# A change to a kernel

A Trainium2 kernel in raw Bass. Each change is traced through the code before it is run; then its result is given, and at the end why.

## The inputs

The reference program's inputs, by name, type and shape:

~~~text
x: float32 [4, 1024, 256]
ctx_2048: float32 [4, 64, 512]
L0_attn_w_qkva: float32 [256, 768]
L0_attn_gamma: float32 [256]
L0_xattn_Wq: float32 [256, 1024]
L0_xattn_Wkv: float32 [512, 2048]
L0_xattn_null_kv: float32 [2, 64]
L0_xattn_Wout: float32 [1024, 256]
L0_xattn_ln_scale: float32 [256]
L0_xattn_ln_bias: float32 [256]
L0_ffn_w_gate: float32 [1024, 256]
L0_ffn_w_up: float32 [1024, 256]
L0_ffn_w_down: float32 [256, 1024]
~~~

## The kernel

This version passes the check below. Parts that the changes do not touch are left out, as marked.

~~~python
from contextlib import ExitStack
import concourse.bass as bass
from concourse import mybir
F32 = mybir.dt.float32
F32R = mybir.dt.float32r
BF16 = mybir.dt.bfloat16
I16 = mybir.dt.int16
ALU = mybir.AluOpType
ACT = mybir.ActivationFunctionType
AX = mybir.AxisListType
P = 128
MAGIC = 12582912.0
QMAX = 127.0
CLIP = 1e-5
def decoder_layer(nc, x, ctx_in, w_qkva, gamma, Wq, Wkv, null_kv, Wout, ln_scale, ln_bias,
                  w_gate, w_up, w_down, out):
    B, N, D = x.shape
    MK, CTX = ctx_in.shape[1:]
    INNER = Wq.shape[1]
    DH = null_kv.shape[1]
    H = INNER // DH
# ... lines 22 to 24 left out
    KD = D // P
    GT = 4
    GN = GT * P
    NG = T // GT
    HC = INNER // P
    J = MK + 1
    HB = H // 2
    CC = CTX // P
    FC = FI // P
    BM = B * MK
    assert (KD, GT, DH, MK, H, N // GN) == (2, 4, 64, 64, 16, 2) and BM == 256 and HB * MK == 512
    x_t = x.rearrange("b n d -> (b n) d").rearrange("(t p) d -> p t d", p=P)
    out_t = out.rearrange("b n d -> (b n) d").rearrange("(t p) d -> p t d", p=P)
    with ExitStack() as stack:
# ... lines 39 to 45 left out
        def banks(b, n):
            return psum[:, b:b + n, :]
        xs = sbuf("xs", [P, T, D])
# ... lines 49 to 58 left out
        expo = sbuf("expo", [P, 2 * GT])
        wscale = sbuf("wscale", [P, 4])
        rstd2 = sbuf("rstd2", [P, T])
# ... lines 62 to 74 left out
        ve2 = sbuf("ve2", [P, GT])
# ... lines 76 to 93 left out
        with ExitStack() as early:
            region_w = early.enter_context(nc.sbuf_tensor("region_w", [P, KD * B * H * MK], F32))
            region_a = early.enter_context(nc.sbuf_tensor("region_a", [P, GT * D + 4 * KD * GN], F32))
            w1hi = early.enter_context(nc.sbuf_tensor("w1hi", [P, KD, 3 * D], F32R))
            w1lo = early.enter_context(nc.sbuf_tensor("w1lo", [P, KD, 3 * D], F32R))
            xT1hi = early.enter_context(nc.sbuf_tensor("xT1hi", [P, 2, KD, GN], F32R))
            xT1lo = early.enter_context(nc.sbuf_tensor("xT1lo", [P, 2, KD, GN], F32R))
            region_b = early.enter_context(nc.sbuf_tensor("region_b", [P, 2048 + 9216], F32))
# ... lines 102 to 106 left out
        region_d = sbuf("region_d", [P, 9216])
# ... lines 108 to 115 left out
        a = carve(region_a, [("xn", GD), ("hid", 2 * KD * GN), ("y", 2 * KD * GN)])
# ... lines 117 to 123 left out
        f = carve(region_b, [("wq", KD * INNER), ("wout", HC * D), ("ctx", 2 * CTX),
                             ("wv", CC * INNER), ("ctxT", CC * BM),
                             ("kvT", 4 * BM)])
        wq_raw = f["wq"].rearrange("p (k n) -> p k n", k=KD)
        wout = f["wout"].rearrange("p (c n) -> p c n", c=HC)
        ctx_raw = f["ctx"].rearrange("p (r n) -> p r n", r=2)
        wv = f["wv"].rearrange("p (k n) -> p k n", k=CC)
        ctxT = f["ctxT"].rearrange("p (k n) -> p k n", k=CC)
        xT1hi_flat = xT1hi[:, :, :, :].rearrange("p r k n -> p (r k n)")
        xT1lo_flat = xT1lo[:, :, :, :].rearrange("p r k n -> p (r k n)")
        ctxThi = xT1hi_flat[:, 0:CC * BM].rearrange("p (k n) -> p k n", k=CC)
        kvwhi = xT1hi_flat[:, CC * BM:].rearrange("p (r k n) -> p r k n", r=2, k=CC)
        kvwlo = xT1lo_flat[:, 0:CC * BM].rearrange("p (r k n) -> p r k n", r=2, k=CC)
# ... lines 137 to 145 stand in the diff
        def slot_of(h):
            return h - h % 4 + 2 * (h % 2) + (h % 4) // 2
        vw_flat = VW[:, :, :, :].rearrange("p b c n -> p (b c n)")
        wk = vw_flat[:, 0:CC * INNER].rearrange("p (k n) -> p k n", k=CC)
        wqT = vw_flat[:, CC * INNER:CC * INNER + HC * D].rearrange("p (c n) -> p c n", c=HC)
        xn1 = [a["xn"].rearrange("p (t d) -> p t d", t=GT),
               vw_flat[:, B * HC * D - GD:].rearrange("p (t d) -> p t d", t=GT)]
        WN = FI * D // P
        raw = [region_w[:, i * WN:(i + 1) * WN] for i in range(3)]
        at = 3 * WN
        tern = [region_w[:, at:at + WN // 2].bitcast(BF16), region_w[:, at + WN // 2:at + WN].bitcast(BF16),
                vw_flat[:, CC * INNER + HC * D:CC * INNER + HC * D + WN // 2].bitcast(BF16)]
        s = carve(region_d, [("y", 2 * D), ("z", 2 * D), ("nT", 2 * D // 2), ("nh", FI // 2), ("free", D),
                             ("xn", 4 * D), ("e", 2 * H * J), ("nhT", FI // 2), ("gap", 480),
                             ("p", 2 * H * MK), ("pT", HC * P)])
        xn2 = s["xn"].rearrange("p (r d) -> p r d", r=4)
# ... lines 162 to 168 left out
        nh_end = s["xn"][:, 0:FI // 2].bitcast(BF16)
        nhT3 = [r["nhT"].bitcast(BF16).rearrange("p (k n) -> p k n", k=FC) for r in (s, c)]
        nq3 = c["nq"].bitcast(I16)
# ... lines 172 to 177 left out
        wout_loaded = sem("wout_loaded")
        ctx_loaded = sem("ctx_loaded")
        wk_loaded = sem("wk_loaded")
        wv_loaded = sem("wv_loaded")
# ... lines 182 to 208 left out
        y_merged = sem("y_merged")
        x1_done = sem("x1_done")
        st2_done = sem("st2_done")
        mv2_done = sem("mv2_done")
        ve2_done = sem("ve2_done")
        rstd2_done = sem("rstd2_done")
        nmr2_done = sem("nmr2_done")
# ... lines 216 to 221 left out
        wqT_psum = sem("wqT_psum")
        wqT0_ready = sem("wqT0_ready")
        wqT1_ready = sem("wqT1_ready")
        nulls_negated = sem("nulls_negated")
# ... lines 226 to 245 left out
        tern_ready = sem("tern_ready")
        wT_ready = [sem(f"wT_ready{i}") for i in range(3)]
        xn2_ready = sem("xn2_ready")
# ... lines 249 to 304 left out
        def positive(value):
            return not isinstance(value, int) or value > 0
        def registers(eng, *values):
            return [value if isinstance(value, int) else eng.to_reg(value) for value in values]
        def exists(n, count):
            return not isinstance(n, int) or 0 <= n < count
        def upto(n, count):
            return min(n, count) if isinstance(n, int) else n
        def filling(n):
            return isinstance(n, int) and 0 <= n < 5
        late_pairs = VW[:, :, HC // 2:, :].rearrange("p b c n -> p b (c n)")
        wsum = VW[:, B - 1, HC - 1, :]
        def e_of(t):
            return late_pairs[:, 2 * t:2 * t + 2, 0:HB * J] if t < 2 else \
                e2[:, t % 2, :].rearrange("p (r n) -> p r n", r=2)
        def p_of(t):
            return p2[:, 1 - t % 2, :]
        def score_bank(t):
            return 6 if t < 2 else 0
        def gate_bank(n):
            return 4 if n < T - 2 else 0
        def nh_of(t):
# ... lines 327 to 334 stand in the diff
            return n >> 1
        def batch(n):
            b = n >> (TB.bit_length() - 1)
            return b if isinstance(b, int) else b.with_bounds(min_val=0, max_val=B - 1)
        def groups(step):
            for g in range(-2, NG + 2):
                step(g, g % 2)
        def steps(step):
            for n in range(T):
                step(n, n % 4)
        block = stack.enter_context(nc.Block())
        @block.sync
        def _(sp):
            def load_by_columns(i, w):
                for k in range(w.shape[1] // P):
                    at = k * w.shape[0]
                    sp.dma_start(raw[i][:, at:at + w.shape[0]].rearrange("p (o c) -> p o c", c=P),
                                 w[:, k * P:(k + 1) * P].rearrange("(o p) c -> p o c", p=P)).then_inc(ffn_loaded[i], 16)
            def weight_T(i, wT):
                sp.wait_ge(tern_ready, i + 1)
                sp.dma_start_transpose(wT[:, :, :].rearrange("p k (o c) -> p (k o) c", c=P), tern[i]).then_inc(wT_ready[i], 16)
            sp.dma_start(xs[:, GT * 0:GT * 1, :], x_t[:, GT * 0:GT * 1, :]).then_inc(x_loaded[0], 16)
            sp.dma_start(w1, w_qkva.rearrange("(k p) n -> p k n", p=P)) \
                .then_inc(w1_loaded, 16)
            sp.dma_start(gcol[:, :], gamma.rearrange("(k p) -> p k", p=P),
                 allow_slow_non_contiguous=True) \
                .then_inc(gcol_loaded, 16)
            sp.dma_start(xs[:, GT * 1:GT * 2, :], x_t[:, GT * 1:GT * 2, :]).then_inc(x_loaded[1], 16)
            sp.dma_start(xs[:, GT * 2:GT * 3, :], x_t[:, GT * 2:GT * 3, :]).then_inc(x_loaded[2], 16)
            load_by_columns(0, w_gate)
            load_by_columns(1, w_up)
            sp.dma_start(xs[:, GT * 3:, :], x_t[:, GT * 3:, :]).then_inc(x_loaded[3], 16)
            load_by_columns(2, w_down)
            sp.dma_start(ctx_raw, ctx_in.rearrange("b m c -> (b m) c").rearrange("(r p) c -> p r c", p=P)) \
                .then_inc(ctx_loaded, 16)
            sp.dma_start(wq_raw, Wq.rearrange("(k p) n -> p k n", p=P)) \
                .then_inc(wq_loaded, 16)
            sp.dma_start(wk, Wkv[:, 0:INNER].rearrange("(k p) n -> p k n", p=P)) \
                .then_inc(wk_loaded, 16)
            for i in range(2):
                sp.dma_start(nulls[0:DH, i:i + 1], null_kv[i].rearrange("(d o) -> d o", o=1)) \
# ... lines 376 to 385 stand in the diff
                .then_inc(ln_loaded, 16)
            def transpose_y(g):
                for plane in range(2):
                    sp.wait_ge(y_split, 2 * (g - WHOLE_Y) + plane + 1)
                    if g > WHOLE_Y:
                        sp.wait_ge(y_merged, 2 * (g - WHOLE_Y))
                    sp.dma_start_transpose(y_planes_T[:, plane, :, :], y_planes[:, plane, :]) \
                        .then_inc(y_plane_T[plane], 16)
            for g in range(WHOLE_Y, NG - 1):
                transpose_y(g)
            weight_T(0, wgT)
# ... lines 397 to 404 stand in the diff
                    sp.wait_ge(down_psum, t - 1)
                sp.dma_start_transpose(nhT3[t % 2], nh_of(t)).then_inc(nhT_ready[t % 2], 16)
            def transpose_z(t):
                sp.wait_ge(n3_ready, t + 1)
                if t > 1:
                    sp.wait_ge(up_psum, t - 1)
                sp.dma_start_transpose(nT3[:, t % 2, :, :], n3[:, t % 2, :]).then_inc(nT_ready[t % 2], 16)
            def store(t):
                sp.wait_ge(x3_done, t + 1)
                sp.dma_start(out_t[:, t, :], xs[:, t, :]).then_inc(stored, 16)
            def stages2_3(n, u4):
                if n == T - 1:
                    transpose_z(n - 3)
# ... lines 418 to 440 left out
            sp.wait_ge(stored, 16 * T)
        @block.gpsimd
        def _(pool):
            pool.memset(expo[:, 0:GT], -0.5).then_inc(consts_set, 1)
            pool.memset(expo[:, GT:2 * GT], 0.5).then_inc(consts_set, 1)
# ... lines 446 to 453 left out
            pool.memset(nvsel[:, :], 0.0).then_inc(nvsel_zero, 1)
            pool.wait_ge(consts_set, 2)
            def rounded(i):
                pool.wait_ge(wrecip_done, 1)
                pool.tensor_scalar(raw[i], raw[i], wrecip[:, (2, 3, 0)[i]:(2, 3, 0)[i] + 1], MAGIC, ALU.mult, ALU.add) \
                    .then_inc(magic_added, 1)
                pool.wait_ge(magic_added, i + 1)
                pool.tensor_scalar(raw[i], raw[i], 1.0, -MAGIC, ALU.mult, ALU.add).then_inc(round_done, 1)
            def split_context():
                pool.wait_ge(q_psum, NG)
                pool.wait_ge(ctxT_ready, 1)
                pool.tensor_copy(ctxThi, ctxT).then_inc(ctxT_hi_ready, 1)
                pool.wait_ge(ctxT_hi_ready, 1)
# ... lines 467 to 489 stand in the diff
                    pool.tensor_tensor(rows, rows, yTs, ALU.add).then_inc(x1_done, 1)
# ... lines 491 to 500 stand in the diff
                        .then_inc(nulls_negated, 1)
                    rounded(0)
                    rounded(1)
                if isinstance(g, int) and g == NG - 1:
                    rounded(2)
            groups(stage1)
            split_kvw(WHOLE)
# ... lines 508 to 513 stand in the diff
            pool.wait_ge(wout_loaded, 16)
            pool.tensor_tensor(wsum, wout[:, 0, :], wout[:, 1, :], ALU.add).then_inc(wout_summed, 1)
            for pair in range(2, HC):
                pool.wait_ge(wout_summed, pair - 1)
                pool.tensor_tensor(wsum, wsum, wout[:, pair, :], ALU.add).then_inc(wout_summed, 1)
            split_kvw(HC + 5)
            def add_output(t):
                v = t % 2
                pool.wait_ge(y2_ready, t + 1)
                pool.tensor_tensor(y2[:, v, :], y2[:, v, :], ls_bc[:, :], ALU.mult).then_inc(y2_scaled, 1)
                pool.wait_ge(y2_scaled, t + 1)
                pool.tensor_tensor(y2[:, v, :], y2[:, v, :], lb_bc[:, :], ALU.add).then_inc(y2_biased, 1)
                pool.wait_ge(y2_biased, t + 1)
                pool.tensor_tensor(xs[:, t, :], xs[:, t, :], y2[:, v, :], ALU.add).then_inc(x2_done, 1)
            def probabilities(t):
# ... lines 529 to 532 left out
                if t < 2:
                    if t == 1:
                        pool.wait_ge(kvw_ready, 2 * HC - WHOLE)
                    for hh in range(2):
                        heads = slice(hh * HB, (hh + 1) * HB)
                        pool.tensor_tensor(p_of(t).rearrange("p (h j) -> p h j", j=MK)[:, heads, :],
                                           e_of(t)[:, hh, :].rearrange("p (h j) -> p h j", j=J)[:, :, 0:MK],
                                           rden[:, v, heads].unsqueeze(2).broadcast_to([P, HB, MK]), ALU.mult) \
                            .then_inc(*((p_ready, 1) if hh == 1 else (p_first, 1)))
                else:
                    e = e2[:, v, :].rearrange("p (h j) -> p h j", j=J)
                    pool.tensor_tensor(p_of(t).rearrange("p (h j) -> p h j", j=MK), e[:, :, 0:MK],
                                       rden[:, v, :].unsqueeze(2).broadcast_to([P, H, MK]), ALU.mult) \
# ... lines 546 to 555 left out
            def deviation4(t):
# ... lines 557 to 560 left out
                pool.tensor_scalar(sc4[:, u, 0:1], mv4[:, u, 1:2], 1e-5, None, ALU.add).then_inc(ve4_done, 1)
                pool.wait_ge(ve4_done, t + 1)
                pool.tensor_tensor(sc4[:, u, 1:2], sc4[:, u, 0:1], expo[:, 0:1], ALU.pow).then_inc(rstd4_done, 1)
                pool.wait_ge(rstd4_done, t + 1)
                pool.tensor_scalar(sc4[:, u, 2:3], mv4[:, u, 0:1], sc4[:, u, 1:2], -1.0, ALU.mult, ALU.mult) \
                    .then_inc(nmr4_done, 1)
            def deviation3(t):
                u = t % 2
                pool.wait_ge(mv3_done, t + 1)
                pool.tensor_scalar(sc3[:, u, 0:1], mv3[:, u, 1:2], 1e-6, None, ALU.add).then_inc(ve3_done, 1)
                pool.wait_ge(ve3_done, t + 1)
                pool.tensor_tensor(sc3[:, u, 1:2], sc3[:, u, 0:1], expo[:, 0:1], ALU.pow).then_inc(rstd3_done, 1)
                pool.wait_ge(rstd3_done, t + 1)
                pool.tensor_scalar(sc3[:, u, 2:3], mv3[:, u, 0:1], sc3[:, u, 1:2], -1.0, ALU.mult, ALU.mult) \
                    .then_inc(nmr3_done, 1)
            def quantise_z(t):
                v = t % 2
                pool.wait_ge(qr_done, t + 1)
                pool.tensor_scalar(z3[:, v, :], z3[:, v, :], qr[:, v, 1:2], MAGIC, ALU.mult, ALU.add) \
# ... lines 580 to 583 left out
                pool.tensor_scalar(n3[:, v, :], z3[:, v, :], 1.0, -MAGIC, ALU.mult, ALU.add).then_inc(n3_ready, 1)
# ... lines 585 to 607 left out
            deviation4(T - 2)
            quantise_z(T - 3)
            deviation3(T - 1)
            cast_h(T - 6)
            add_output(T - 1)
            quantise_z(T - 2)
            deviation4(T - 1)
            cast_h(T - 5)
            quantise_z(T - 1)
            for t in range(T - 4, T - 1):
                cast_h(t)
        @block.scalar
        def _(act):
            act.preload_act_table(ACT.Sigmoid)
# ... lines 622 to 633 stand in the diff
                    act.wait_ge(y1_done, g)
                    for plane in range(2):
                        if g - 1 > WHOLE_Y:
                            act.wait_ge(y_plane_T[plane], 16 * (g - 1 - WHOLE_Y))
                        act.activation(y_planes[:, plane, :], y_plane(v, plane), ACT.Copy).then_inc(y_split, 1)
                if exists(g - 1, WHOLE_Y):
                    act.wait_ge(yT_psum, g)
                    if positive(g - 1):
                        act.wait_ge(x1_done, g - 1)
                    act.activation(yTs, banks(6, 2).rearrange("p b (t d) -> p (b t) d", d=D), ACT.Copy) \
                        .then_inc(yT_copied, 1)
                if exists(g, NG):
                    act.wait_ge(a_psum, g + 1)
                    if positive(2 * g):
# ... lines 648 to 650 left out
                    act.activation(hid[:, u, :, :], banks(2, 2), ACT.Sigmoid).then_inc(sig_ready, 1)
                if exists(g + 1, NG):
# ... lines 653 to 655 left out
                    act.activation(xT1hi[:, v, :, :], banks(0, 2), ACT.Copy).then_inc(xT1_hi, 1)
                if exists(g + 2, NG):
# ... lines 658 to 660 left out
                    for t in range(GT):
                        act.activation(xn1[u][:, t, :], xs[:, (g + 2) * GT + t, :], ACT.Identity,
                                       bias=nmr1[:, u, t:t + 1], scale=r1[:, u, t:t + 1]).then_inc(xn1_done, 1)
                if g in (1, 2, 3):
                    absum_of(g - 1)
                if g in (COPIED + 1, COPIED + 2):
                    merge_y(g - 1)
                if isinstance(g, int) and g == NG - 1:
                    act.wait_ge(ctxT_psum, 1)
                    act.activation(ctxT.rearrange("p k n -> p (k n)"), banks(0, 2).rearrange("p b n -> p (b n)"),
                                   ACT.Copy).then_inc(ctxT_ready, 1)
            act.wait_ge(w1_loaded, 16)
            act.wait_ge(gcol_loaded, 16)
# ... lines 674 to 684 stand in the diff
                    act.wait_ge(fold_psum, i - 3 if i - 4 < HC else HC + (i - 4 - HC) // 2 + 1)
# ... lines 686 to 693 stand in the diff
                for half_ in range(2):
                    at = slot_of(2 * i + half_) * MK
                    act.activation(Mhi[:, :, :, at:at + MK],
                                   bank(2 + 2 * (i % 2) + half_).rearrange("p (k b j) -> p k b j", k=KD, b=B),
                                   ACT.Copy).then_inc(m_hi, 1)
            def put_values_second(q):
                if q == 0:
                    act.wait_ge(wT_ready[2], 16)
                if q == 2:
                    act.wait_ge(p_ready, 2)
                act.wait_ge(fold_psum, HC + q + 1)
                for half_ in range(2):
                    act.activation(VW[:, 2:4, 2 * q + half_, :], bank(3 + 2 * half_).rearrange("p (b n) -> p b n", b=2),
                                   ACT.Copy).then_inc(vw_second, 1)
            def norm2(n, slot):
                act.activation(xn2[:, slot, :], xs[:, n, :], ACT.Identity, bias=nmr2[:, bass.ds(n, 1)],
                               scale=rstd2[:, bass.ds(n, 1)]).then_inc(xn2_ready, 1)
# ... lines 711 to 715 left out
            def xT2_pair(q, r):
# ... lines 717 to 719 left out
                act.activation(xT2hi[:, r, :, :], bank(6).rearrange("p (k n) -> p k n", k=KD), ACT.Copy) \
                    .then_inc(xT2_ready, 1)
            def norm_out(n, v):
# ... lines 723 to 725 left out
                act.activation(y2[:, v, :], bank(7, D), ACT.Identity, bias=sc3[:, v, 2:3],
                               scale=sc3[:, v, 1:2]).then_inc(y2_ready, 1)
            def silu_gate(n, v):
                if n < T - 2:
                    act.preload_act_table(ACT.Silu)
# ... lines 731 to 734 left out
                act.activation(hid3[v], banks(gate_bank(n), 2).rearrange("p b n -> p (b n)"), ACT.Silu,
                               scale=hzw[:, (n - 5) % 4, 2:3]).then_inc(silu_ready, 1)
            def quantise_h(t):
                if t < T - 6:
                    act.wait_ge(qr_done, t + 3)
                else:
                    act.wait_ge(qrh_done, t - (T - 6) + 1)
                if t > 0:
                    act.wait_ge(nh_ready, t)
                act.wait_ge(h_ready, t + 1)
                act.activation(nq3, hid3[t % 2], ACT.Copy, scale=qr[:, t % 2, 0:1]).then_inc(hq_done, 1)
            def norm3(n, v):
                act.wait_ge(nmr4_done, n - 2)
                if positive(n - 4):
# ... lines 749 to 765 stand in the diff
                act.wait_ge(sim_sub, 2 * t + 2)
                e = e_of(t) if t < 2 else e2[:, t % 2, :]
# ... lines 768 to 773 stand in the diff
            put_kvT(HC + 3)
            put_kvT(HC + 4)
            put_values_second(1)
            put_kvT(HC + 5)
            exponential(1)
            put_kvT(HC + 6)
            put_kvT(HC + 7)
            put_values_second(2)
# ... lines 782 to 787 stand in the diff
                u, v = u4 % 2, 1 - u4 % 2
                even = u4 % 2 == 0 and exists(n, T - 4)
                if n == T - 2:
                    act.preload_act_table(ACT.Silu)
                if n == T - 1:
                    silu_gate(n, v)
                if exists(n - 1, T):
                    norm_out(n, v)
                if exists(n, T):
                    act.wait_ge(pT0_psum, n + 1)
                    if positive(n):
                        act.wait_ge(out_psum, n)
                    act.activation(pT[:, 0:HC // 2, :], bank(4).rearrange("p (c n) -> p c n", n=P), ACT.Copy) \
                        .then_inc(pT0_ready, 1)
                    act.wait_ge(pT1_psum, n + 1)
                    act.activation(pT[:, HC // 2:HC, :], bank(5).rearrange("p (c n) -> p c n", n=P), ACT.Copy) \
# ... lines 804 to 834 left out
            act.activation(nhT3[(T - 1) % 2][:, 0:FC // 2, :].rearrange("p k n -> p (k n)"),
                           bank(4).bitcast(BF16)[:, 0:FI // 2], ACT.Copy).then_inc(last_T, 1)
        @block.vector
        def _(dve):
            def ternary(i):
                dve.wait_ge(round_done, i + 1)
                dve.tensor_scalar(tern[i], raw[i], 1.0, -1.0, ALU.min, ALU.max).then_inc(tern_ready, 1)
            def stats2(g):
                dve.wait_ge(x1_done, g + 1)
                for t in range(GT):
                    dve.bn_stats(st2[:, t, :], xs[:, g * GT + t, :]).then_inc(st2_done, 1)
                for t in range(GT):
                    dve.wait_ge(st2_done, GT * g + t + 1)
                    dve.bn_aggr(mv2[:, t, :], st2[:, t, :]).then_inc(mv2_done, 1)
                dve.wait_ge(mv2_done, GT * (g + 1))
                dve.tensor_scalar(ve2[:, :], mv2[:, :, 1], 1e-5, None, ALU.add).then_inc(ve2_done, 1)
            def shift2(g):
                dve.wait_ge(rstd2_done, g + 1)
# ... lines 853 to 858 stand in the diff
                                  ALU.subtract).then_inc(xT1_ready, 1)
            def stage1(g, u):
                v = 1 - u
                if exists(g + 2, NG):
                    dve.wait_ge(x_loaded[min(g + 2, 3) if isinstance(g, int) else 3], 16)
                    for t in range(GT):
                        dve.bn_stats(st1[:, t, :], xs[:, (g + 2) * GT + t, :]).then_inc(st1_done, 1)
                    for t in range(GT):
                        count, = registers(dve, GT * (g + 2) + t + 1)
                        dve.wait_ge(consts_set, 2)
                        dve.wait_ge(st1_done, count)
                        dve.bn_aggr(mv1[:, t, :], st1[:, t, :]).then_inc(mv1_done, 1)
                    dve.wait_ge(mv1_done, GT * (g + 3))
                    dve.tensor_scalar(pw_in[:, 0:GT], mv1[:, :, 1], 1e-5, None, ALU.add).then_inc(pw_in_set, 1)
                    dve.tensor_scalar(pw_in[:, GT:2 * GT], mv1[:, :, 1], 0.0, None, ALU.max) \
# ... lines 874 to 885 stand in the diff
                    dve.scalar_tensor_tensor(out=nrm[:, 0, :], in0=pw_out[:, 0:GT], scalar=D ** 0.5,
                                             in1=pw_out[:, GT:2 * GT], op0=ALU.mult, op1=ALU.mult) \
                        .then_inc(nrm_done, 1)
                    dve.wait_ge(nrm_done, 3 * (g + 2) + 1)
                    dve.tensor_scalar(nrm[:, 1, :], nrm[:, 0, :], 1e-12, None, ALU.max).then_inc(nrm_done, 1)
                    dve.wait_ge(nrm_done, 3 * (g + 2) + 2)
                    dve.reciprocal(nrm[:, 2, :], nrm[:, 1, :]).then_inc(nrm_done, 1)
                    dve.wait_ge(nrm_done, 3 * (g + 2) + 3)
                    if positive(GT * (g + 1)):
                        dve.wait_ge(xn1_done, GT * (g + 1))
                    dve.scalar_tensor_tensor(out=r1[:, u, :], in0=pw_out[:, 0:GT], scalar=D ** 0.5,
                                             in1=nrm[:, 2, :], op0=ALU.mult, op1=ALU.mult) \
                        .then_inc(r1_done, 1)
                    dve.wait_ge(r1_done, g + 3)
                    dve.scalar_tensor_tensor(out=nmr1[:, u, :], in0=mv1[:, :, 0], scalar=-1.0, in1=r1[:, u, :],
                                             op0=ALU.mult, op1=ALU.mult).then_inc(nmr1_done, 1)
                if isinstance(g, int) and g == -2:
                    for k in range(KD):
                        dve.wait_ge(w1_hi, k + 1)
                        dve.scalar_tensor_tensor(out=w1lo[:, k, :], in0=w1[:, k, :], scalar=gcol[:, k:k + 1],
                                                 in1=w1hi[:, k, :].bitcast(F32), op0=ALU.mult,
                                                 op1=ALU.subtract).then_inc(w1_split, 1)
                if isinstance(g, int) and g == NG - 1:
                    ternary(0)
                if isinstance(g, int) and g == NG:
                    ternary(2)
                if exists(g, NG):
# ... lines 913 to 916 left out
                    for k in range(KD):
                        dve.tensor_tensor_scan(out=hid[:, u, k, :], data0=hid[:, u, k, :], data1=bank(4 + k),
                                               initial=hid[:, v, k, GN - 1:GN] if u == 1 else 0.0,
                                               op0=ALU.mult, op1=ALU.add).then_inc(hid_done, 1)
                if exists(g + 1, NG) and not (isinstance(g, int) and g == -1):
                    xT1_lesser(g + 1, v)
                if exists(g, NG):
                    dve.wait_ge(q_psum, g + 1)
                    dve.wait_ge(hid_done, 2 * g + 2)
                    if positive(g - 1) and g - 2 < WHOLE_Y:
                        dve.wait_ge(yT_psum, g - 1)
                    elif positive(g - 1):
                        dve.wait_ge(y_split, 2 * (g - 1 - WHOLE_Y))
                    dve.tensor_tensor(y1[:, u, :, :], banks(2, 2), hid[:, u, :, :], ALU.mult) \
# ... lines 931 to 942 stand in the diff
                    dve.tensor_scalar(wscale[:, 2:4], bank(6, 2), 1.0 / (FI * D), CLIP, ALU.mult, ALU.max) \
                        .then_inc(wscale_done, 1)
                    dve.tensor_scalar(wscale[:, 0:2], psum[:, 6, 2:3].broadcast_to([P, 2]), 1.0 / (FI * D), CLIP,
                                      ALU.mult, ALU.max).then_inc(wscale_done, 1)
                    dve.wait_ge(wscale_done, 2)
                    dve.reciprocal(wrecip[:, :], wscale[:, :]).then_inc(wrecip_done, 1)
            groups(stage1)
            def put_keys_lo(i):
                for half_ in range(2):
                    at = slot_of(2 * i + half_) * MK
                    dve.wait_ge(m_hi, 2 * i + half_ + 1)
                    dve.tensor_tensor(Mlo[:, :, :, at:at + MK],
                                      bank(2 + 2 * (i % 2) + half_).rearrange("p (k b j) -> p k b j", k=KD, b=B),
                                      Mhi[:, :, :, at:at + MK].bitcast(F32), ALU.subtract).then_inc(m_lo, 1)
            def put_values_first(q):
                if q == 0:
                    dve.wait_ge(wT_ready[2], 16)
                if q == 2:
                    dve.wait_ge(p_ready, 1)
                dve.wait_ge(fold_psum, HC + q + 1)
                for half_ in range(2):
                    dve.tensor_copy(VW[:, 0:2, 2 * q + half_, :], bank(2 + 2 * half_).rearrange("p (b n) -> p b n", b=2)) \
                        .then_inc(vw_first, 1)
            def xT2_lesser(q, r):
                dve.wait_ge(xT2_ready, q + 1)
                dve.tensor_tensor(xT2lo[:, r, :, :], bank(6).rearrange("p (k n) -> p k n", k=KD), xT2hi[:, r, :, :].bitcast(F32),
                                  ALU.subtract).then_inc(xT2_lo_ready, 1)
            for i in range(HC):
# ... lines 971 to 976 stand in the diff
                dve.wait_ge(sim_psum, 2 * n + hh + 1)
                if hh == 0:
                    if positive(n):
                        dve.wait_ge(shift_done, n)
                    if positive(n - 1):
                        dve.wait_ge(p_ready, n - 1)
                dve.tensor_reduce(mx[:, hh, :], scores, AX.X, ALU.max).then_inc(max_done, 1)
                dve.wait_ge(max_done, 2 * n + hh + 1)
                if hh == 1:
                    null = e_of(n).rearrange("p r (h j) -> p r h j", j=J)[:, :, :, MK]
                    dve.tensor_scalar(null, mx[:, :, :], 0.0, None, ALU.max).then_inc(shift_done, 1)
                dve.scalar_tensor_tensor(out=e[:, :, 0:MK], in0=mx[:, hh, :].unsqueeze(2).broadcast_to([P, HB, MK]),
                                         scalar=0.0, in1=scores, op0=ALU.max, op1=ALU.subtract).then_inc(sim_sub, 1)
            def exp_sum(n, slot):
                dve.wait_ge(exp_done, n + 1)
                if n < 2:
                    dve.tensor_reduce(den[:, :].rearrange("p (r h) -> p r h", r=2),
                                      e_of(n).rearrange("p r (h j) -> p r h j", j=J), AX.X, ALU.add).then_inc(den_done, 1)
                else:
                    dve.tensor_reduce(den[:, :], e2[:, slot, :].rearrange("p (h j) -> p h j", j=J), AX.X, ALU.add) \
# ... lines 997 to 1012 left out
            row = slice(DH // 2, DH // 2 + 1)
# ... lines 1014 to 1016 left out
            def hidden_layer(n, v):
# ... lines 1018 to 1020 left out
                dve.scalar_tensor_tensor(out=hid3[v], in0=banks(2, 2).rearrange("p b n -> p (b n)"),
                                         scalar=hzw[:, (n - 5) % 4, 3:4], in1=hid3[v], op0=ALU.mult, op1=ALU.mult) \
# ... lines 1023 to 1027 left out
            def hidden_weight(t, v):
                dve.tensor_scalar(hzw[:, (t + 2) % 4, 0:1], qs[:, v, 0:1], wscale[:, 0:1], None, ALU.mult) \
                    .then_inc(hw_done, 1)
            def stats4(t):
# ... lines 1032 to 1034 left out
                dve.bn_stats(st4[:, t % 2, :], xs[:, t, :]).then_inc(st4_done, 1)
# ... lines 1036 to 1042 left out
            def scales(t, hidden_too):
# ... lines 1044 to 1048 left out
                dve.tensor_scalar(qs[:, v, both], amax[:, v, both], CLIP, 1.0 / QMAX, ALU.max, ALU.mult) \
# ... lines 1050 to 1052 left out
                if hidden_too:
                    dve.tensor_tensor(hzw[:, t % 4, :].rearrange("p (r c) -> p r c", r=2),
                                      wscale[:, :].rearrange("p (r c) -> p r c", r=2),
                                      qs[:, v, :].unsqueeze(2).broadcast_to([P, 2, 2]), ALU.mult).then_inc(zw_done, 1)
                else:
                    dve.tensor_scalar(hzw[:, t % 4, 2:4], wscale[:, 2:4], qs[:, v, 1:2], None, ALU.mult) \
                        .then_inc(zw_done, 1)
            def scale_h(t):
                v = t % 2
                dve.wait_ge(hmax_done, t + 1)
                dve.tensor_scalar(qs[:, v, 0:1], amax[:, v, 0:1], CLIP, 1.0 / QMAX, ALU.max, ALU.mult) \
# ... lines 1064 to 1067 left out
            def residual(n):
# ... lines 1069 to 1073 left out
                dve.scalar_tensor_tensor(out=xs[:, n, :], in0=bank(5, D), scalar=hzw[:, (n + 2) % 4, 0:1],
                                         in1=xs[:, n, :], op0=ALU.mult, op1=ALU.add) \
                    .then_inc(x3_done, 1)
            def stages2_3(n, u4):
                u, v = u4 % 2, 1 - u4 % 2
                head = isinstance(n, int) and n < 5
# ... lines 1080 to 1154 left out
            dve.tensor_scalar(row, row, qr[:, (T - 1) % 2, 0:1], MAGIC, ALU.mult, ALU.add).then_inc(last_scaled, 1)
            dve.wait_ge(last_scaled, 1)
            dve.wait_ge(nhT_ready[(T - 1) % 2], 16 * ((T - 1) // 2))
            dve.tensor_scalar(nh_of(T - 1), row, 1.0, -MAGIC, ALU.mult, ALU.add).then_inc(last_quantised, 1)
# ... lines 1159 to 1166 left out
        def _(pe):
# ... lines 1168 to 1173 left out
            def kv_T(i):
                if positive(i - 1):
                    pe.wait_ge(kvT_ready, i - 1)
                if i < WHOLE:
                    pe.wait_ge(ctxT_ready, 1)
                    pe.wait_ge(wk_loaded, 16)
                    group(bank(i % 2, BM), [(wk[:, k, i * P:(i + 1) * P], ctxT[:, k, :]) for k in range(CC)]) \
# ... lines 1181 to 1184 left out
                for j, (w, c_) in enumerate(((kvwhi, ctxThi), (kvwhi, ctxTlo), (kvwlo, ctxThi))):
                    if j == 2:
                        pe.wait_ge(kvw_ready, i - WHOLE + 1)
                    for k in range(CC):
                        mm = pe.matmul(bank(i % 2, BM), w[:, i % 2, k, :], c_[:, k, :], start=j == 0 and k == 0,
                                       stop=j == 2 and k == CC - 1)
                mm.then_inc(fT_psum, 1)
            def stage1(g, u):
# ... lines 1193 to 1202 left out
                if exists(g, NG):
# ... lines 1204 to 1208 left out
                if g == NG:
                    kv_T(0)
                if exists(g - 1, WHOLE_Y):
# ... lines 1212 to 1220 left out
                if exists(g, NG):
# ... lines 1222 to 1226 left out
                if exists(g + 1, NG):
# ... lines 1228 to 1235 left out
                if isinstance(g, int) and g == NG - 1:
                    pe.wait_ge(ctx_loaded, 16)
                    pe.wait_ge(xT1_ready, NG)
                    for k in range(CC):
# ... lines 1240 to 1243 left out
                if exists(g, NG):
# ... lines 1245 to 1247 left out
                if g == 5:
                    pe.wait_ge(absum_done, 3)
                    pe.wait_ge(yT_copied, WHOLE_Y)
                    group(bank(6, 3), [(ones[:, :], absum[:, :])]).then_inc(tot_psum, 1)
            groups(stage1)
            def wq_T(part):
# ... lines 1254 to 1257 left out
                mm.then_inc(wqT_psum, 1)
            def fold_keys(i):
                pe.wait_ge(wqT0_ready, 1)
                pe.wait_ge(wqT1_ready, 1)
# ... lines 1262 to 1265 left out
                for k in range(KD):
                    for half_ in range(2):
                        rows = slice(half_ * DH, (half_ + 1) * DH)
                        mm = pe.matmul(psum[:, first + half_, k * BM:(k + 1) * BM], wqT[rows, i, k * P:(k + 1) * P],
                                       kvT[rows, i % 4, :], start=True, stop=True)
                mm.then_inc(fold_psum, 1)
            def fold_values(q):
                pe.wait_ge(wout_loaded, 16)
# ... lines 1274 to 1278 left out
                for b in range(B):
                    if q > 0 and b == B // 2:
                        pe.wait_ge(vw_second, 2 * q)
                    for half_ in range(2):
                        for column in range(2):
                            rows, pair = slice(half_ * DH, (half_ + 1) * DH), 2 * q + column
                            mm = pe.matmul(psum[column * MK:(column + 1) * MK, 2 + 2 * half_ + b // 2,
                                                (b % 2) * D:(b % 2 + 1) * D],
                                           kvT[rows, pair % 4, b * MK:(b + 1) * MK], wout[rows, pair, :],
# ... lines 1288 to 1303 left out
            pe.wait_ge(y1_done, NG)
            wq_T(0)
            pe.wait_ge(hid_done, 2 * NG)
# ... lines 1307 to 1464 left out
~~~

## The check

Each version is built for the chip and then run in the instruction-level simulator with its race detector on. The run must end, and the outputs must be finite and agree with the reference within bounds. A version can fail by a data race, a semaphore race, a deadlock, NaN or inf, wrong values, a read of memory that it has not written, or a refusal by the build. The simulator fills memory that was never written with NaN and refuses most reads of bytes that still belong to an earlier tile.

## Change 1, to the kernel above

~~~diff
--- before.py
+++ after.py
@@ -137,9 +137,8 @@
         ctxTlo = xT1lo_flat[:, CC * BM:].rearrange("p (k n) -> p k n", k=CC)
         kvT = f["kvT"].rearrange("p (r n) -> p r n", r=4)
         yTs = f["kvT"].rearrange("p (t d) -> p t d", t=GT)
-        y_planes = f["wv"][:, 0:KD * GN].bitcast(I16).rearrange("p (s n) -> p s n", s=2)
-        y_planes_T = f["wv"][:, KD * GN:2 * KD * GN].bitcast(I16).rearrange("p (s j d) -> p s j d", s=2, d=P)
-        yTs_planes = f["wv"][:, 2 * KD * GN:3 * KD * GN]
+        y_planes = f["wout"][:, 0:KD * GN].bitcast(I16).rearrange("p (s n) -> p s n", s=2)
+        y_planes_T = f["wout"][:, KD * GN:2 * KD * GN].bitcast(I16).rearrange("p (s j d) -> p s j d", s=2, d=P)
         COPIED = 5
         WHOLE_Y = 4
         WHOLE = 4
@@ -327,8 +326,10 @@
             return nh_end if t >= T - 6 and t % 2 == 0 else nh3
         def y_plane(u, plane):
             return a["y"][:, u * KD * GN:(u + 1) * KD * GN].bitcast(I16).rearrange("p (n s) -> p n s", s=2)[:, :, plane]
-        def merged_plane(plane):
-            return yTs_planes.bitcast(I16).rearrange("p (t k d s) -> p k t d s", t=GT, k=KD, s=2)[:, :, :, :, plane]
+        def rows_of_y(g):
+            return f["kvT"] if g < NG - 2 else a["xn"] if g < NG - 1 else f["ctx"]
+        def merged_plane(g, plane):
+            return rows_of_y(g).bitcast(I16).rearrange("p (t k d s) -> p k t d s", t=GT, k=KD, s=2)[:, :, :, :, plane]
         def turned_plane(plane):
             return y_planes_T[:, plane, :, :].rearrange("p (k t) d -> p k t d", k=KD)
         def half(n):
@@ -376,10 +377,8 @@
                     .then_inc(null_loaded, 16)
                 sp.dma_start(nulls[DH:P, i:i + 1], null_kv[i].rearrange("(d o) -> d o", o=1)) \
                     .then_inc(null_loaded, 16)
-            wv_rows = Wkv[:, INNER:2 * INNER].rearrange("(k p) n -> p k n", p=P)
-            sp.dma_start(wv[:, CC - 1:, :], wv_rows[:, CC - 1:, :]).then_inc(wv_loaded, 16)
-            sp.dma_start(wout, Wout.rearrange("(c p) n -> p c n", p=P)) \
-                .then_inc(wout_loaded, 16)
+            sp.dma_start(wv, Wkv[:, INNER:2 * INNER].rearrange("(k p) n -> p k n", p=P)) \
+                .then_inc(wv_loaded, 16)
             sp.dma_start(ls_bc[:, :], ln_scale.rearrange("(o d) -> o d", o=1).broadcast_to([P, D])) \
                 .then_inc(ln_loaded, 16)
             sp.dma_start(lb_bc[:, :], ln_bias.rearrange("(o d) -> o d", o=1).broadcast_to([P, D])) \
@@ -397,8 +396,9 @@
             weight_T(1, wuT)
             transpose_y(NG - 1)
             weight_T(2, wdT)
-            sp.wait_ge(x1_done, NG)
-            sp.dma_start(wv[:, 0:CC - 1, :], wv_rows[:, 0:CC - 1, :]).then_inc(wv_loaded, 16)
+            sp.wait_ge(y_merged, 2 * (NG - WHOLE_Y))
+            sp.dma_start(wout, Wout.rearrange("(c p) n -> p c n", p=P)) \
+                .then_inc(wout_loaded, 16)
             def transpose_h(t):
                 sp.wait_ge(nh_ready, t + 1)
                 if t > 1:
@@ -467,23 +467,24 @@
                 pool.tensor_tensor(ctxTlo, ctxT, ctxThi.bitcast(F32), ALU.subtract).then_inc(ctxT_lo_ready, 1)
             def split_kvw(i):
                 w = (wk if i < HC else wv)[:, :, (i % HC) * P:(i % HC + 1) * P]
-                pool.wait_ge(wk_loaded if i < HC else wv_loaded, 16 if i < HC else 32)
+                pool.wait_ge(wk_loaded if i < HC else wv_loaded, 16)
                 if i > WHOLE + 1:
                     pool.wait_ge(fT_psum, i - 1)
                 pool.tensor_copy(kvwhi[:, i % 2, :, :], w).then_inc(kvw_hi, 1)
                 pool.wait_ge(kvw_hi, i - WHOLE + 1)
                 pool.tensor_tensor(kvwlo[:, i % 2, :, :], w, kvwhi[:, i % 2, :, :].bitcast(F32), ALU.subtract) \
                     .then_inc(kvw_ready, 1)
+            def deviation2(g):
+                pool.wait_ge(ve2_done, g + 1)
+                pool.tensor_tensor(rstd2[:, g * GT:(g + 1) * GT], ve2[:, :], expo[:, 0:GT], ALU.pow).then_inc(rstd2_done, 1)
             def stage1(g, u):
                 if exists(g + 2, NG):
                     pool.wait_ge(pw_in_set, 2 * (g + 2) + 2)
                     pool.tensor_tensor(pw_out[:, :], pw_in[:, :], expo[:, :], ALU.pow).then_inc(pw_done, 1)
                 if g == NG:
                     split_context()
-                if exists(g - 2, NG):
-                    pool.wait_ge(ve2_done, g - 1)
-                    pool.tensor_tensor(rstd2[:, (g - 2) * GT:(g - 1) * GT], ve2[:, :], expo[:, 0:GT], ALU.pow) \
-                        .then_inc(rstd2_done, 1)
+                if exists(g - 2, NG - 1):
+                    deviation2(g - 2)
                 if exists(g - 1, WHOLE_Y):
                     pool.wait_ge(yT_copied, g)
                     rows = xs[:, (g - 1) * GT:g * GT, :]
@@ -491,10 +492,10 @@
                 elif exists(g - 1, COPIED):
                     for plane in range(2):
                         pool.wait_ge(y_plane_T[plane], 16)
-                        pool.tensor_copy(merged_plane(plane), turned_plane(plane)).then_inc(y_merged, 1)
+                        pool.tensor_copy(merged_plane(g - 1, plane), turned_plane(plane)).then_inc(y_merged, 1)
                     pool.wait_ge(y_merged, 2)
                     rows = xs[:, (g - 1) * GT:g * GT, :]
-                    pool.tensor_tensor(rows, rows, yTs_planes.rearrange("p (t d) -> p t d", t=GT), ALU.add).then_inc(x1_done, 1)
+                    pool.tensor_tensor(rows, rows, yTs, ALU.add).then_inc(x1_done, 1)
                 if isinstance(g, int) and g == NG - 2:
                     pool.wait_ge(null_loaded, 64)
                     pool.tensor_scalar(nulls_neg[:, :], nulls[:, :], -1.0, 0.0, ALU.mult, ALU.add) \
@@ -508,6 +509,8 @@
             split_kvw(WHOLE + 1)
             for i in range(WHOLE + 2, HC + 5):
                 split_kvw(i)
+                if i == HC + 2:
+                    deviation2(NG - 1)
             pool.wait_ge(nvsel_zero, 1)
             for row in (0, DH // 2):
                 pool.tensor_copy(nvsel[:, row:row + 1], nulls[:, 1:2]).then_inc(nv_set, 1)
@@ -622,12 +625,12 @@
             def absum_of(i):
                 act.wait_ge(ffn_loaded[i], FFN_LOADS[i])
                 act.activation(tern[i], raw[i], ACT.Abs, accum_out=absum[:, i:i + 1]).then_inc(absum_done, 1)
-            def merge_y(g):
-                for plane in range(2):
+            def merge_y(g, planes=(0, 1)):
+                for plane in planes:
                     act.wait_ge(y_plane_T[plane], 16 * (g - WHOLE_Y + 1))
                     if plane == 0:
                         act.wait_ge(x1_done, g)
-                    act.activation(merged_plane(plane), turned_plane(plane), ACT.Copy).then_inc(y_merged, 1)
+                    act.activation(merged_plane(g, plane), turned_plane(plane), ACT.Copy).then_inc(y_merged, 1)
             def stage1(g, u):
                 v = 1 - u
                 if exists(g - 1, NG) and g - 1 >= WHOLE_Y:
@@ -674,11 +677,6 @@
             for k in range(KD):
                 act.activation(w1hi[:, k, :], w1[:, k, :], ACT.Copy, scale=gcol[:, k:k + 1]).then_inc(w1_hi, 1)
             groups(stage1)
-            act.preload_act_table(ACT.Exp)
-            act.wait_ge(wqT_psum, 1)
-            act.activation(wqT[:, 0:HC // 2, :].rearrange("p c n -> p (c n)"),
-                           banks(2, 2).rearrange("p b n -> p (b n)"), ACT.Copy, scale=DH ** -0.5) \
-                .then_inc(wqT0_ready, 1)
             def put_kvT(i):
                 act.wait_ge(fT_psum, i + 1)
                 if positive(i - 3):
@@ -686,8 +684,15 @@
                 null = 0 if i < HC else 1
                 act.activation(kvT[:, i % 4, :], bank(i % 2, BM), ACT.Identity, bias=nulls_neg[:, null:null + 1]) \
                     .then_inc(kvT_ready, 1)
+            act.wait_ge(nulls_negated, 1)
+            put_kvT(0)
+            act.wait_ge(wqT_psum, 1)
+            act.activation(wqT[:, 0:HC // 2, :].rearrange("p c n -> p (c n)"),
+                           banks(2, 2).rearrange("p b n -> p (b n)"), ACT.Copy, scale=DH ** -0.5) \
+                .then_inc(wqT0_ready, 1)
             def put_keys_hi(i):
                 if i == 0:
+                    act.wait_ge(tern_ready, 3)
                     act.wait_ge(wT_ready[0], 16)
                     act.wait_ge(wT_ready[1], 16)
                 act.wait_ge(fold_psum, i + 1)
@@ -749,17 +754,16 @@
                     act.wait_ge(n3_ready, n - 4)
                 act.activation(z3[:, v, :], xs[:, n - 3, :], ACT.Identity, bias=sc4[:, v, 2:3],
                                scale=sc4[:, v, 1:2]).then_inc(z_ready, 1)
-            act.wait_ge(nulls_negated, 1)
-            put_kvT(0)
             for i in range(HC):
                 put_kvT(i + 1)
                 if i == HC - 1:
                     xT2_pair(0, 0)
-                if i == 0:
-                    merge_y(NG - 1)
                 put_keys_hi(i)
+                if i in (1, 2):
+                    merge_y(NG - 1, (i - 1,))
                 if i == 5:
-                    act.wait_ge(nmr2_done, NG)
+                    act.wait_ge(nmr2_done, 1)
+                    act.wait_ge(x1_done, NG)
                     norm2_pair(0, 0)
             def exponential(t):
                 act.wait_ge(shift_done, t + 1)
@@ -768,6 +772,7 @@
                 act.activation(e, e, ACT.Exp, scale=-1.0).then_inc(exp_done, 1)
             put_kvT(HC + 1)
             put_kvT(HC + 2)
+            act.preload_act_table(ACT.Exp)
             norm2_pair(1, 1)
             exponential(0)
             put_values_second(0)
@@ -782,6 +787,7 @@
             xT2_pair(1, 1)
             act.wait_ge(vnull_psum, 1)
             act.activation(vnull[:, :], psum[0:NR, 7, 0:D], ACT.Copy).then_inc(vnull_hi, 1)
+            act.wait_ge(nmr2_done, NG)
             norm2(4, 0)
             put_values_second(3)
             def stages2_3(n, u4):
@@ -853,6 +859,16 @@
                 dve.scalar_tensor_tensor(out=nmr2[:, g * GT:(g + 1) * GT], in0=mv2[:, :, 0], scalar=-1.0,
                                          in1=rstd2[:, g * GT:(g + 1) * GT], op0=ALU.mult, op1=ALU.mult) \
                     .then_inc(nmr2_done, 1)
+            def add_y(g):
+                rows = xs[:, g * GT:(g + 1) * GT, :]
+                dve.wait_ge(y_merged, 2 * (g + 1 - WHOLE_Y))
+                dve.tensor_tensor(rows, rows, rows_of_y(g).rearrange("p (t d) -> p t d", t=GT), ALU.add) \
+                    .then_inc(x1_done, 1)
+            def query_weights():
+                dve.wait_ge(wqT_psum, 2)
+                dve.tensor_scalar(wqT[:, HC // 2:HC, :].rearrange("p c n -> p (c n)"),
+                                  banks(4, 2).rearrange("p b n -> p (b n)"), DH ** -0.5, None, ALU.mult) \
+                    .then_inc(wqT1_ready, 1)
             def xT1_lesser(g, slot):
                 dve.wait_ge(xT1_hi, g + 1)
                 dve.tensor_tensor(xT1lo[:, slot, :, :], banks(0, 2), xT1hi[:, slot, :, :].bitcast(F32),
@@ -874,12 +890,11 @@
                         .then_inc(pw_in_set, 1)
                 if isinstance(g, int) and g == -1:
                     xT1_lesser(g + 1, v)
-                if exists(g - 2, NG) and g - 2 >= COPIED:
-                    rows = xs[:, (g - 2) * GT:(g - 1) * GT, :]
-                    dve.wait_ge(y_merged, 2 * (g - 1 - WHOLE_Y))
-                    dve.tensor_tensor(rows, rows, yTs_planes.rearrange("p (t d) -> p t d", t=GT), ALU.add) \
-                        .then_inc(x1_done, 1)
-                if exists(g - 2, NG):
+                if g == NG:
+                    query_weights()
+                if exists(g - 2, NG - 1) and g - 2 >= COPIED:
+                    add_y(g - 2)
+                if exists(g - 2, NG - 1):
                     stats2(g - 2)
                 if exists(g + 2, NG):
                     dve.wait_ge(pw_done, g + 3)
@@ -931,12 +946,7 @@
                         .then_inc(y1_done, 1)
                 if isinstance(g, int) and g == NG - 1:
                     ternary(1)
-                if isinstance(g, int) and g == NG:
-                    dve.wait_ge(wqT_psum, 2)
-                    dve.tensor_scalar(wqT[:, HC // 2:HC, :].rearrange("p c n -> p (c n)"),
-                                      banks(4, 2).rearrange("p b n -> p (b n)"), DH ** -0.5, None, ALU.mult) \
-                        .then_inc(wqT1_ready, 1)
-                if exists(g - 2, NG):
+                if exists(g - 2, NG - 1):
                     shift2(g - 2)
                 if g == 5:
                     dve.wait_ge(tot_psum, 1)
@@ -971,6 +981,12 @@
                 if i == HC - 1:
                     xT2_lesser(0, 0)
                 put_keys_lo(i)
+                if i == 3:
+                    add_y(NG - 1)
+                if i == 4:
+                    stats2(NG - 1)
+                if i == HC - 1:
+                    shift2(NG - 1)
             def softmax_half(n, hh, u):
                 scores = bank(score_bank(n) + hh).rearrange("p (h j) -> p h j", j=MK)
                 e = e_of(n)[:, hh, :].rearrange("p (h j) -> p h j", j=J)
~~~

### Trace

1. Hunks in order.
- y_planes and y_planes_T move from f["wv"] to f["wout"]; yTs_planes goes.
- rows_of_y(g) gives f["kvT"], a["xn"] or f["ctx"]; merged_plane takes g.
- wv becomes one early DMA; the wout DMA moves behind `sp.wait_ge(y_merged, 2 * (NG - WHOLE_Y))`.
- split_kvw waits wv_loaded 16; deviation2 is split out, and group 7's runs after split_kvw(HC + 2).
- Pool merges and adds group 4 through kvT.
- ScalarE: merge_y takes planes, put_kvT(0) precedes the wqT copy, put_keys_hi(0) gains a tern_ready wait, merge_y(7) sits at i = 1, 2, i == 5 waits nmr2_done 1 and x1_done NG, the Exp preload moves, and nmr2_done NG precedes norm2(4, 0).
- VectorE: add_y and query_weights are split out; query_weights comes first at g == NG; group 7's add, statistics and shift move to i = 3, 4, 7.

2. Sizes. `(KD, GT, DH, MK, H, N // GN) == (2, 4, 64, 64, 16, 2)` and BM 256 give B = 4, D = 256, T = 32, NG = 8, INNER = 1024, HC = 8. region_b has 11264 elements: 2048 + 2048 + 1536·CC + 1024, so CC = 4 and CTX = 512. f["ctx"], f["kvT"] and a["xn"] each hold 1024 fp32, which is 2048 int16, the 4·2·128·2 that merged_plane splits. f["wout"] has 2048 and holds two planes areas of 1024 exactly. No shape fails.

3. Can the planes in f["wout"] meet the wout DMA? The first plane write is ScalarE at g = 5 and the last transpose is transpose_y(7). The DMA waits y_merged 8. The increments are 2 from Pool (group 4) and 2 each from ScalarE for groups 5, 6 and 7. The last two follow waits on y_plane_T 64, so both final transposes have landed and turned_plane has been read. Both readers, `pool.wait_ge(wout_loaded, 16)` and fold_values, wait for the load. This closes.

4. Does the early wv load meet another tenant? The printed tenants of f["wv"] were the planes, and they have left. Another early carve over region_b would stand in the omitted lines, so nothing is claimed of it. wv_loaded now totals 16, and split_kvw waits 16.

5. kvT for groups 4 and 5. Pool at g = 5 runs deviation2(3) first, `pool.wait_ge(ve2_done, g + 1)` = 4, and VectorE's stats2(3) waited x1_done 4. Pool's group 3 read of yTs has therefore completed before Pool overwrites it. merge_y(5) waits x1_done 5, so group 4's add is done. add_y(5) waits y_merged 4. Then put_kvT(0), now earlier, overwrites kvT: ScalarE has passed merge_y(6) at g = 7, whose plane 0 waited x1_done 6, which is add_y(5). The write is ordered.

6. a["xn"] for group 6. xn1[0] last receives group 6 at ScalarE g = 4. PE turns it at g = 5, and ScalarE copies banks(0, 2) to xT1hi at its own g = 5; the wait for PE there is in lines left out. Under that wait the merge at g = 7 follows the read. add_y(6) at g = 8 waits y_merged 6.
A later M tensor may reuse region_a. Its writers are ScalarE after `act.wait_ge(tern_ready, 3)`, or VectorE itself. ternary(2) comes after add_y(6) and stats2(6), and stats2(6) waits x1_done 7, so that read is complete in either case.

7. f["ctx"] for group 7. PE's last ctx read ends before ctxT_psum, on which ScalarE waited at g = 7. Plane 0 is merged at i = 1 after x1_done 7, plane 1 at i = 2. add_y(7) at i = 3 waits y_merged 8, so no half-written word is added and every int16 of the 2048 has a writer.

8. query_weights now precedes ternary(2). Formerly wqT1_ready, through fold_psum, put Mhi's writes after ternary(2)'s read of raw[2] in region_w. Is that ordering lost? The new tern_ready 3 wait in put_keys_hi(0) restores it, and wT_ready[0] and [1] cover the transposes' reads of tern. Its PSUM: wq_T(0) follows y1_done 8 and the next part hid_done 16, both from VectorE's g = 7, so waiting wqT_psum 2 at g = 8 needs nothing later from VectorE.

9. Deadlock in the stage end. ScalarE's put_kvT(0) needs fT_psum 1, which is kv_T(0) at PE g == 8, needing ctxT_ready (ScalarE g = 7) and wk_loaded. Pool's g = 8 deviation2(6) waits ve2_done 7, VectorE after query_weights; PE's kv_T(0) to kv_T(3) use unsplit wk and ctxT, so PE does not need Pool there. SP reaches weight_T(2) with tern_ready 3, then waits y_merged 8; ScalarE's i = 0 to 2 need wT_ready[0], [1], already issued before it, and fold_keys, which does not read wout. No cycle.

10. The moved group 7 chain. Pool's split_kvw(10) waits fT_psum 9, so kv_T(8) waits kvT_ready 7, given by put_kvT(6) at the start of ScalarE i = 5. deviation2(7) then waits ve2_done 8 from VectorE i = 4, which needs m_hi 10 from ScalarE i = 4. VectorE's shift2(7) at i = 7 waits rstd2_done 8. ScalarE at i = 5 waits x1_done 8, VectorE i = 3, needing m_hi 8 only. Every arrow points back in time. Later kv_T(11) and on need split_kvw(11), after deviation2(7), which is not blocked by them.

11. Does VectorE overwrite ve2 or mv2 early? stats2(7) comes after shift2(6), which waited rstd2_done 7, so Pool's read is finished. mv2's reader shift2(6) comes before add_y(7) on VectorE, and stats2(7) waits x1_done 8, add_y(7)'s increment, so that read is complete too.

12. Early norm2: nmr2_done 1 covers tiles 0 to 3. norm2_pair's body is left out; the following norm2(4, 0) after four slots suggests that pairs 0 and 1 take tiles 0 to 3. Tile 4 and later wait nmr2_done 8. Each rstd2 and nmr2 slice has one writer.

13. The Exp preload now stands just before exponential(0); between are Copy and Identity, which the Trainium skill's ScalarE page says every table set holds. Int16 copies through fp32 are exact, and the operands are SBUF.

14. Weighing: no printed line yields a fault. The riskiest new access is put_kvT(0) over kvT after add_y(5), closed by merge_y(6)'s `act.wait_ge(x1_done, g)`. The remaining doubt lies in aliases inside omitted lines: region_b's early use, and late tensors over f["ctx"]. The forecast is a pass.

Verdict before the run: it passes the check (chance of passing: 82 in 100).

### Result

The version passed the check. It also gave the right result on a Trainium2 chip.

## Why change 1 passed

A near version failed with a data race:

~~~text
RaceCondition: Single-core race (core 0)
WRITE(region_d) without proper synchronization with prior op READ(region_b) which is DVE instruction #242, but this WRITE is only synchronized with DVE instructions through #241.
Prior Instruction I-3033 : DVE TensorTensor wait:S[y_merged]>=8 out=[dt.float32@xs_set+7168:[[8192, 128], [1, 1024]]] in=[dt.float32@xs_set+7168:[[8192, 128], [1, 1024]], dt.float32@region_b_set+4096:[[11264, 128], [1, 1024]]] op=AluOpType.add  update:S[x1_done]++1
[cut]
~~~

From that version to this one:

~~~diff
--- before.py
+++ after.py
@@ -764,4 +764,5 @@
                 if i == 5:
                     act.wait_ge(nmr2_done, 1)
+                    act.wait_ge(x1_done, NG)
                     norm2_pair(0, 0)
             def exponential(t):
~~~

The tightest place is `norm2_pair(0, 0)` on ScalarE at `i == 5`. `rows_of_y(7)` is now `f["ctx"]`, region_b + 4096, and VectorE reads it in `add_y(NG - 1)` at `i == 3`. region_b belongs to `early`; region_d is allocated afterwards, and the message shows the two overlapping. `norm2` writes `xn2`, carved from region_d.

The old wait `act.wait_ge(nmr2_done, NG)` would have covered that read, since `shift2(7)` follows the add. The change lowers it to `act.wait_ge(nmr2_done, 1)`, which says nothing of group 7. The added `act.wait_ge(x1_done, NG)` asks for 8, and the eighth increment is `add_y(7)`'s own.

The near version lacks that line. The message names the reader, I-3033, VectorE #242, waiting y_merged 8 and reading region_b_set+4096. The write was ordered only through #241, likely `put_keys_lo(3)`, just before the add. The writer is cut from the message; likely it is `norm2_pair(0, 0)`.

The deciding rule comes from the message and the code: a buffer may be reused by another engine only after a wait that covers its last reader. The Trainium skill's overview agrees that the engines are independent and that unsynchronised access to the same memory is a hazard.

The trace in hindsight. The forecast was right, but no step closed the real risk. Step 10 met the deciding wait, "ScalarE at i = 5 waits x1_done 8, VectorE i = 3", and used it only against deadlock. Step 7 closed the ctx add without following the later overwrite. Step 14 left "late tensors over f["ctx"]" as a doubt, though `region_d` is printed as allocated after the `early` tensors; the result settles that this overlap is ordered.

Step 14 is false in "The riskiest new access is put_kvT(0) over kvT": the riskier one is the region_d write over `f["ctx"]`, guarded by `act.wait_ge(x1_done, NG)`. Step 10's "needing m_hi 8 only" leaves out the y_merged 8 that `add_y(7)` also waits for; it comes from ScalarE `i == 2`, so the order still holds. The other counts tested (4, 6, 8, 16, 64, 1536·CC) agree with the code.

Steps 6 and 12 rested on left-out lines, step 12 on a guess from four slots. The pass also settles step 4's doubt about other carves of region_b.

To carry over. When a change gives a buffer a new late reader and lowers a wait elsewhere, list the tensors allocated over that buffer and check that the first overwrite still follows a wait that covers that reader.
